# A change to a kernel

A Trainium2 kernel in Tile for eight cores. Each change is traced through the code before it is run; then its result is given, and at the end why.

## The inputs

From the reference program:

~~~python
kernel_name = 'mk_adaln_d1_jaxref_r4_555c22'
~~~

The reference program's inputs, by name, type and shape, before any split over the cores:

~~~text
L0_attn_x: bfloat16 [4, 512, 512]
L0_attn_Wq: bfloat16 [512, 2048]
L0_attn_bq: bfloat16 [2048]
L0_attn_Wk: bfloat16 [512, 2048]
L0_attn_bk: bfloat16 [2048]
L0_attn_Wv: bfloat16 [512, 2048]
L0_attn_bv: bfloat16 [2048]
L0_attn_Wo: bfloat16 [2048, 512]
L0_attn_bo: bfloat16 [512]
L0_ffn_gate_weight: bfloat16 [8, 512]
L0_ffn_w_gate: bfloat16 [8, 352, 512]
L0_ffn_w_up: bfloat16 [8, 352, 512]
L0_ffn_w_down: bfloat16 [8, 512, 352]
L0_ffn_sw_gate: bfloat16 [704, 512]
L0_ffn_sw_up: bfloat16 [704, 512]
L0_ffn_sw_down: bfloat16 [512, 704]
L0_c: bfloat16 [4, 512]
L0_wmod: bfloat16 [512, 3072]
~~~

## The kernel

This version passes the check below.

~~~python
from contextlib import ExitStack
import concourse.bass as bass
from concourse import mybir
from concourse.libnrt import PhysicalAddress, get_dma_mask_from_physical, logical_to_physical_core_id
BF = mybir.dt.bfloat16
F32 = mybir.dt.float32
I32 = mybir.dt.int32
ACT = mybir.ActivationFunctionType
ALU = mybir.AluOpType
AX = mybir.AxisListType
PSUM = bass.MemoryType.PSUM
ALL = [list(range(8))]
MESH = ("core_a", "core_b", "hbm")
P = 128
def phys_of(arm, rank):
    lg = arm.logical - arm.logical % 8 + rank
    return logical_to_physical_core_id(lg, arm.node_id_4, trn_type="TRN2")
def route(arm, rank):
    phys = phys_of(arm, rank)
    pa = PhysicalAddress.from_phys(phys, node_id=arm.node_id_4)
    return dict(pid=pa.pnc, routing_id=pa.rid, dma_engine_mask=get_dma_mask_from_physical(arm.pa.phys, phys))
def engines(arm, src, dst):
    return bin(get_dma_mask_from_physical(phys_of(arm, src), phys_of(arm, dst))).count("1")
def input_shard_spec():
    return {
        "L0_attn_x": (("core_a", "core_b"), None, None),
        "L0_c": (("core_a", "core_b"), None),
        "L0_attn_Wq": (None, "hbm"),
        "L0_attn_bq": ("hbm",),
        "L0_attn_Wk": (None, "hbm"),
        "L0_attn_bk": ("hbm",),
        "L0_attn_Wv": (None, "hbm"),
        "L0_attn_bv": ("hbm",),
        "L0_ffn_w_gate": (MESH, None, None),
        "L0_ffn_w_up": (MESH, None, None),
        "L0_ffn_w_down": (MESH, None, None),
        "L0_ffn_sw_gate": (MESH, None),
        "L0_ffn_sw_up": (MESH, None),
        "L0_ffn_sw_down": (None, MESH),
    }
def kernel(tc, ins, outs):
    nc = tc.nc
    out = outs[0]
    x_d = ins["L0_attn_x"]
    wq_d, wk_d, wv_d, wo_d = (ins["L0_attn_" + k] for k in ("Wq", "Wk", "Wv", "Wo"))
    bq_d, bk_d, bv_d, bo_d = (ins["L0_attn_" + k] for k in ("bq", "bk", "bv", "bo"))
    gw_d = ins["L0_ffn_gate_weight"]
    wmod_d, c_d = ins["L0_wmod"], ins["L0_c"]
    pid_s = nc.sync.partition_id()
    pid_v = nc.vector.partition_id()
    pid_g = nc.gpsimd.partition_id()
    SC = 1.0 / (128.0 ** 0.5)
    with ExitStack() as top:
        top.enter_context(tc.manual_schedule())
        pool = lambda name, bufs=1, **k: top.enter_context(tc.tile_pool(name=name, bufs=bufs, **k))
        per = pool("per")
        dram = pool("drm", space=bass.MemoryType.DRAM)
        w8 = pool("w8")
        xpool = pool("x2p")
        bab = pool("bab")
        px_ = pool("pexp", bufs=3)
        sp = pool("small", bufs=8)
        dp = pool("diag", bufs=2)
        pA = pool("pA", bufs=3, space=PSUM)
        pT = pool("pT", bufs=2, space=PSUM)
        pO = pool("pO", bufs=2, space=PSUM)
        pY = pool("pY", bufs=1, space=PSUM)
        gu = [[per.tile([P, 8, 2, 440], BF, name="gu%d%d" % (a, z)) for z in range(2)] for a in range(2)]
        wd = per.tile([P, 8, 3, 512], BF, name="wd")
        wdr = dram.tile([8, 56, 512], BF, name="wdr")
        recd = dram.tile([4, 512, 512], BF, name="recd")
        wdc = per.tile([112, 4, 512], BF, name="wdc")
        ident = per.tile([P, P], BF, name="ident")
        maskb = per.tile([P, 512], BF, name="maskb")
        gab = per.tile([P, 512], F32, name="gab")
        gbb = per.tile([P, 512], F32, name="gbb")
        modc = per.tile([P, 16], F32, name="modc")
        gwT = per.tile([P, 4, 8], BF, name="gwT")
        sc2 = per.tile([P, 4, 2], BF, name="sc2")
        mh = per.tile([P, 1], F32, name="mh")
        mh2 = per.tile([P, 2], F32, name="mh2")
        kT = per.tile([P, 8, 512], BF, name="kT")
        vv = per.tile([P, 4, 1024], BF, name="vv")
        kTp = per.tile([P, 8, 512], BF, name="kTp")
        vvp = per.tile([P, 4, 1024], BF, name="vvp")
        qT = per.tile([P, 16, 32, 8], BF, name="qT")
        oT = per.tile([P, 16, 256], BF, name="oT")
        xp = per.tile([P, 2, 512], BF, name="xp")
        bor = per.tile([1, 512], BF, name="bor")
        one1 = per.tile([1, P], BF, name="one1")
        cxs = ExitStack()
        class Unit:
            def __init__(self, pr, u):
                self.pr, self.u = pr, u
                self.kk, self.vv = (kT, vv) if pr < 4 else (kTp, vvp)
                self.ib = 1 if u else 0
                self.heads = (2 * pr, 2 * pr + 1) if u == 0 else (2 * pr + u - 1,)
                self.nz = len(self.heads)
                self.w = 512 if u else 256
            def logits(self, heat):
                w = self.w
                self.s = s = pA.tile([P, 512], F32, name="s", tag="a")
                for _ in range(heat):
                    nc.tensor.matmul(s[:], lhsT=ident[:], rhs=maskb[:], start=True, stop=True)
                for z, h in enumerate(self.heads):
                    nc.tensor.matmul(s[:, z * w:(z + 1) * w], lhsT=qT[:, h, self.ib * 16:(self.ib + 1) * 16, :].rearrange("p a b -> p (a b)"),
                                     rhs=self.kk[:, h % 8, 0:w], start=True, stop=True)
            def rowmax(self):
                self.nm = sp.tile([P, 2], F32, name="nm", tag="nm")
                w = self.w
                for z in range(self.nz):
                    x = self.s[:, z * w:(z + 1) * w]
                    nc.vector.tensor_tensor_reduce(out=x, in0=x, in1=maskb[:, 512 - w:512], scale=-1.0, scalar=3e38, op0=ALU.add, op1=ALU.min,
                                                   accum_out=self.nm[:, z:z + 1])
            def exps(self):
                self.sm = sp.tile([P, 2], F32, name="sm", tag="sm")
                self.p = px_.tile([P, 512], BF, name="p", tag="p")
                w = self.w
                for z in range(self.nz):
                    nc.scalar.activation(self.p[:, z * w:(z + 1) * w], self.s[:, z * w:(z + 1) * w], ACT.Exp, scale=-1.0, bias=self.nm[:, z:z + 1], accum_out=self.sm[:, z:z + 1])
            def recip(self):
                self.rs = sp.tile([P, 2], F32, name="rs", tag="rs")
                nc.vector.reciprocal(self.rs[:, 0:self.nz], self.sm[:, 0:self.nz])
            def diag(self):
                self.dg = dp.tile([P, 2, P], BF, name="dg", tag="dg")
                for z in range(self.nz):
                    nc.vector.tensor_scalar(out=self.dg[:, z, :], in0=ident[:], scalar1=self.rs[:, z:z + 1], scalar2=None, op0=ALU.mult)
            def turn(self):
                self.t = pT.tile([P, 4, P], F32, name="t", tag="t")
                for q in range(4):
                    nc.tensor.matmul(self.t[:, q, :], lhsT=self.p[:, q * P:(q + 1) * P], rhs=self.dg[:, q * P // self.w, :], start=True, stop=True)
            def turned(self, k):
                self.ts = px_.tile([P, 4, P], BF, name="ts", tag="ts")
                if k % 2 == 0 or k > 13 and k % 3:
                    nc.scalar.copy(self.ts[:], self.t[:])
                else:
                    nc.vector.tensor_copy(self.ts[:], self.t[:])
            def values(self):
                nsb = self.w // P
                if self.u < 2:
                    Unit.o = pO.tile([P, 2, P], F32, name="o", tag="o")
                for z, h in enumerate(self.heads):
                    for sb in range(nsb):
                        nc.tensor.matmul(Unit.o[:, h % 2, :], lhsT=self.vv[:, sb, (h % 8) * P:(h % 8 + 1) * P], rhs=self.ts[:, z * nsb + sb, :],
                                         start=(sb == 0), stop=(sb == nsb - 1))
            def valued(self):
                if self.u != 1:
                    nc.scalar.copy(oT[:, 2 * self.pr:2 * self.pr + 2, self.ib * P:(self.ib + 1) * P], Unit.o[:])
        with ExitStack() as ph1:
            ppool = lambda name, bufs=1, **k: ph1.enter_context(tc.tile_pool(name=name, bufs=bufs, **k))
            b4 = ppool("b4")
            e = ppool("early")
            cT = e.tile([P, 4], BF, name="cT")
            with nc.allow_non_contiguous_dma(reason="small"):
                nc.scalar.dma_start(out=cT[:], in_=c_d[0].rearrange("(n p) -> p n", p=P))
                bkc = e.tile([P, 8], BF, name="bkc")
                bqc = e.tile([P, 8], BF, name="bqc")
            xs = bab.tile([P, 4, 512], BF, name="xs", tag="bA")
            xv = x_d[0].rearrange("(n p) d -> p n d", p=P)
            for z in range(2):
                nc.sync.dma_start(out=xs[:, 2 * z:2 * z + 2, :], in_=xv[:, 2 * z:2 * z + 2, :])
            wmv = wmod_d.rearrange("(n p) f -> p n f", p=P)
            def load_wm(g, tag):
                w = (bab if tag == "bB" else b4).tile([P, 4, 512], BF, name="wm%d" % g, tag=tag)
                nc.sync.dma_start(out=w[:], in_=wmv[:, :, g * 512:(g + 1) * 512])
                return w
            wm0 = load_wm(0, "bB")
            wm1 = load_wm(1, "bC")
            with nc.allow_non_contiguous_dma(reason="small"):
                nc.sync.dma_start(out=bkc[:], in_=bk_d.rearrange("(n p) -> p n", p=P))
            wk = w8.tile([P, 4, 1024], BF, name="wk", tag="wA")
            wv = w8.tile([P, 4, 1024], BF, name="wv", tag="wB")
            wq = w8.tile([P, 4, 1024], BF, name="wq", tag="wC")
            nc.sync.dma_start(out=wk[:], in_=wk_d.rearrange("(n p) f -> p n f", p=P))
            nc.sync.dma_start(out=wv[:], in_=wv_d.rearrange("(n p) f -> p n f", p=P))
            nc.gpsimd.memset(ident[:], 0.0)
            nc.gpsimd.affine_select(out=ident[:], in_=ident[:], compare_op=ALU.not_equal, fill=1.0, base=0,
                                    pattern=[[-1, P]], channel_multiplier=1)
            nc.gpsimd.memset(mh[:], -0.5)
            nc.gpsimd.memset(maskb[:, 0:256], 0.0)
            nc.gpsimd.memset(mh2[:, 0:1], -0.25)
            nc.gpsimd.memset(mh2[:, 1:2], -0.5)
            nc.gpsimd.memset(one1[:], 1.0)
            it = e.tile([P, 1], I32, name="it")
            it2 = e.tile([P, 1], I32, name="it2")
            nc.gpsimd.iota(it[:], pattern=[[0, 1]], base=0, channel_multiplier=1)
            si = e.tile([P, 256], BF, name="si")
            nc.gpsimd.iota(si[:], pattern=[[1, 256]], base=0, channel_multiplier=0, allow_small_or_imprecise_dtypes=True)
            zero = qT[:, 0:2].rearrange("p a b c -> p (a b c)")
            nc.vector.memset(zero, 0.0)
            heat = pY.tile([P, 512], F32, name="heat", tag="y")
            def warm(n):
                for _ in range(n):
                    nc.tensor.matmul(heat[:], lhsT=zero[:, 0:P], rhs=zero, start=True, stop=True)
            warm(10)
            cf = e.tile([P, 4], F32, name="cf")
            ce = e.tile([P, 4], F32, name="ce")
            stats = e.tile([P, 4, 6], F32, name="stats")
            mv = e.tile([P, 4, 2], F32, name="mv")
            rstd = e.tile([P, 4], F32, name="rstd")
            xn = b4.tile([P, 4, 512], BF, name="xn", tag="bD")
            hT = e.tile([P, 4, 512], BF, name="hT")
            def mod_cols(w, slot, plus1):
                ps = pO.tile([P, 4], F32, name="pmc", tag="o")
                for m in range(4):
                    for k in range(4):
                        for q in range(2):
                            nc.tensor.matmul(ps[:, m:m + 1], lhsT=w[:, k, m * P:(m + 1) * P], rhs=sc2[:, k, q:q + 1],
                                             start=(k == 0 and q == 0), stop=(k == 3 and q == 1))
                def evac():
                    nc.vector.tensor_scalar(out=modc[:, slot * 4:slot * 4 + 4], in0=ps[:], scalar1=0.5, scalar2=plus1, op0=ALU.mult, op1=ALU.add)
                return evac
            def mod_rows(w, dst, half, sg, ps):
                for k in range(4):
                    for q in range(2):
                        nc.tensor.matmul(ps[:], lhsT=sc2[:, k, q:q + 1].to_broadcast([P, P]), rhs=w[:, k, :], start=(k == 0 and q == 0), stop=(k == 3 and q == 1))
                    if k == 1:
                        yield
                nc.vector.tensor_scalar(out=sg, in0=ps[:], scalar1=0.0, scalar2=0.5, op0=ALU.is_ge, op1=ALU.subtract)
                nc.scalar.activation(dst[:], ps[:], ACT.Abs, scale=half)
                yield
                nc.scalar.activation(dst[:], dst[:], ACT.Relu, bias=mh2[:, int(half == 1.0):int(half == 1.0) + 1])
                yield
                nc.vector.scalar_tensor_tensor(out=dst[:], in0=dst[:], scalar=0.5 * half, in1=sg, op0=ALU.add, op1=ALU.mult)
                yield
            if True:
                nc.scalar.activation(ce[:], cT[:], ACT.Tanh, scale=0.5)
                silu = [lambda: nc.vector.scalar_tensor_tensor(out=cf[:], in0=ce[:], scalar=1.0, in1=cT[:], op0=ALU.add, op1=ALU.mult),
                        lambda: nc.vector.tensor_copy(sc2[:, :, 0], cf[:]),
                        lambda: nc.vector.tensor_sub(sc2[:, :, 1], cf[:], sc2[:, :, 0])]
                for z in range(2):
                    for n in (2 * z, 2 * z + 1):
                        nc.vector.bn_stats(out=stats[:, n, :], in_=xs[:, n, :])
                        if n < 3:
                            silu[n]()
                    for n in (2 * z, 2 * z + 1):
                        nc.vector.bn_aggr(out=mv[:, n, :], in_=stats[:, n, :])
                    zz = slice(2 * z, 2 * z + 2)
                    nc.vector.tensor_scalar(out=rstd[:, zz], in0=mv[:, zz, 1], scalar1=1e-5, scalar2=None, op0=ALU.add)
                    nc.gpsimd.tensor_tensor(out=rstd[:, zz], in0=rstd[:, zz], in1=mh[:].to_broadcast([P, 2]), op=ALU.pow)
                warm(6)
                ev = [mod_cols(wm0, 0, 0.0)]
                warm(2)
                ev.append(mod_cols(wm1, 1, 1.0))
                for n in range(4):
                    nc.vector.tensor_scalar(out=xn[:, n, :], in0=xs[:, n, :], scalar1=mv[:, n, 0:1], scalar2=rstd[:, n:n + 1],
                                            op0=ALU.subtract, op1=ALU.mult)
                    if n > 1:
                        ev[n - 2]()
                for hc in range(4):
                    tp = (pT if hc < 2 else pA).tile([P, 512], BF, name="tp", tag="t" if hc < 2 else "a")
                    for n in range(4):
                        nc.tensor.transpose(tp[:, n * P:(n + 1) * P], xn[:, n, hc * P:(hc + 1) * P], ident[:])
                    if hc % 2:
                        nc.vector.tensor_scalar(out=hT[:, hc, :], in0=tp[:], scalar1=modc[:, 4 + hc:5 + hc], scalar2=modc[:, hc:hc + 1],
                                                op0=ALU.mult, op1=ALU.add)
                    else:
                        nc.scalar.activation(hT[:, hc, :], tp[:], ACT.Identity, bias=modc[:, hc:hc + 1], scale=modc[:, 4 + hc:5 + hc])
                nc.vector.tensor_scalar(out=it2[:], in0=it[:], scalar1=3, scalar2=3, op0=ALU.arith_shift_right, op1=ALU.logical_shift_left)
                tf = e.tile([P, 2], F32, name="tf")
                nc.vector.tensor_tensor(out=it2[:], in0=it2[:], in1=it[:], op=ALU.add)
                nc.vector.tensor_copy(tf[:, 0:1], it2[:])
                nc.vector.tensor_scalar(out=tf[:, 1:2], in0=tf[:, 0:1], scalar1=8.0, scalar2=None, op0=ALU.add)
                tj = e.tile([P, 1], F32, name="tj")
                nc.vector.tensor_copy(tj[:], tf[:, bass.ds(pid_v % 2, 1)])
                nc.vector.tensor_scalar(out=maskb[:, 256:512], in0=si[:], scalar1=tj[:], scalar2=-1e30, op0=ALU.is_gt, op1=ALU.mult)
                with nc.allow_non_contiguous_dma(reason="small"):
                    nc.gpsimd.dma_start(out=bqc[:], in_=bq_d.rearrange("(n p) -> p n", p=P))
                bvb = e.tile([P, 1024], BF, name="bvb")
                nc.gpsimd.dma_start(out=bvb[:], in_=bv_d.rearrange("(o f) -> o f", o=1).to_broadcast([P, 1024]))
                bkf = e.tile([P, 8], F32, name="bkf")
                bqf = e.tile([P, 8], F32, name="bqf")
                bqs = e.tile([P, 8], F32, name="bqs")
                nc.vector.tensor_copy(bkf[:], bkc[:])
                nc.vector.tensor_copy(bqf[:], bqc[:])
                nc.vector.tensor_scalar(out=bqs[:], in0=bqc[:], scalar1=SC, scalar2=None, op0=ALU.mult)
            hTr = e.tile([P, 2, 4, 256], BF, name="hTr")
            jg = pid_g % 2
            nc.gpsimd.tensor_copy(hTr[:, 0], hT[:, :, bass.ds(jg * 256, 256)])
            nc.gpsimd.tensor_copy(hTr[:, 1], hT[:, :, bass.ds(256 - jg * 256, 256)])
            raws = []
            for a in range(2):
                wr, ws = ins["L0_ffn_" + ("w_gate", "w_up")[a]], ins["L0_ffn_" + ("sw_gate", "sw_up")[a]]
                raw = bab.tile([P, 4, 512], BF, name="raw%d" % a, tag="b" + "AB"[a])
                raws.append(raw)
                nc.sync.dma_start(out=raw[:, 0:2, :], in_=wr[0, 0:256].rearrange("(n p) h -> p n h", p=P))
                nc.sync.dma_start(out=raw[0:96, 2, :], in_=wr[0, 256:352])
                nc.sync.dma_start(out=raw[96:128, 2, :], in_=ws[0:32])
                nc.sync.dma_start(out=raw[0:56, 3, :], in_=ws[32:88])
            rawd = b4.tile([P, 4, 512], BF, name="rawd", tag="bC")
            nc.sync.dma_start(out=rawd[:, :, 0:352], in_=ins["L0_ffn_w_down"][0].rearrange("(n p) f -> p n f", p=P))
            nc.sync.dma_start(out=rawd[:, :, 352:440], in_=ins["L0_ffn_sw_down"].rearrange("(n p) f -> p n f", p=P))
            nc.sync.dma_start(out=wq[:], in_=wq_d.rearrange("(n p) f -> p n f", p=P))
            gwr = e.tile([8, 512], BF, name="gwr")
            nc.gpsimd.dma_start(out=gwr[:], in_=gw_d[:, :])
            nc.gpsimd.dma_start(out=bor[:], in_=bo_d.rearrange("(o f) -> o f", o=1))
            xr = x_d[0].rearrange("(i r z) d -> i r z d", i=2, r=16)
            for ib in range(2):
                nc.sync.dma_start(out=xp[:, ib, :], in_=xr[ib][:, bass.ds((pid_s % 2) * 8, 8), :])
            cx = cxs.enter_context(tc.collective(
                replica_groups=ALL, sems=9,
                shared_outs=[kTp[:], vvp[:], wd[:], wdr[:]] + [gu[a][z][:] for a in range(2) for z in range(2)]))
            def swap(i, dst, src):
                for arm in tc.SwitchCoreId([mybir.EngineType.Pool]):
                    to = route(arm, (arm.logical % 8) ^ 1)
                    cx.remote_dma(dst[:].rearrange("p a b -> p (a b)"), src[:].rearrange("p a b -> p (a b)"), remote_sem=cx.sems[i], **to)
            for h in range(8):
                ps = pA.tile([P, 512], F32, name="pk", tag="a")
                for k in range(4):
                    nc.tensor.matmul(ps[:], lhsT=wk[:, k, h * P:(h + 1) * P], rhs=hT[:, k, :], start=(k == 0), stop=(k == 3))
                nc.scalar.activation(kT[:, h, :], ps[:], ACT.Identity, bias=bkf[:, h:h + 1])
            wov = wo_d.rearrange("(z n p) f -> z p n f", p=P, z=2)
            wo0 = w8.tile([P, 8, 512], BF, name="wo0", tag="wA")
            nc.sync.dma_start(out=wo0[:], in_=wov[bass.ds(pid_s % 2, 1)].squeeze(0))
            swap(0, kTp, kT)
            waits = []
            def gather_gu(hz, mg, si_):
                for a in range(2):
                    tp = pT.tile([P, 2, 512], BF, name="tp2", tag="t")
                    for z in range(2):
                        for n in range(4):
                            w = 128 if n < 3 else 56
                            nc.tensor.transpose(tp[:, z, n * P:n * P + w], raws[a][0:w, n, (2 * hz + z) * P:(2 * hz + z + 1) * P], ident[0:w, 0:w])
                    if a:
                        nc.vector.tensor_copy(mg[:, 2 * a:2 * a + 2], tp[:, :, 0:440])
                    else:
                        nc.scalar.copy(mg[:, 2 * a:2 * a + 2], tp[:, :, 0:440])
                    inc = cx.remote_dma_broadcast_einops(gu[a][hz][:].rearrange("p r k f -> p r (k f)"), mg[:, 2 * a:2 * a + 2].rearrange("p k f -> p (k f)"),
                                                         remote_sem=cx.sems[si_ + a], repeat="R p f -> S p R f")
                    waits.append((cx.sems[si_ + a], inc, gu[a][hz][:]))
            mgu0 = b4.tile([P, 4, 440], BF, name="mgu0", tag="bD")
            gather_gu(0, mgu0, 2)
            for n in range(4):
                for cc in range(2):
                    ps = pA.tile([P, 512], F32, name="pv", tag="a")
                    for k in range(4):
                        nc.tensor.matmul(ps[:], lhsT=hT[:, k, n * P:(n + 1) * P], rhs=wv[:, k, cc * 512:(cc + 1) * 512], start=(k == 0), stop=(k == 3))
                    nc.vector.tensor_tensor(out=vv[:, n, cc * 512:(cc + 1) * 512], in0=ps[:], in1=bvb[:, cc * 512:(cc + 1) * 512], op=ALU.add)
            swap(1, vvp, vv)
            mgu1 = xpool.tile([P, 4, 440], BF, name="mgu1", tag="x2")
            gather_gu(1, mgu1, 4)
            wo1 = [bab.tile([P, 4, 512], BF, name="wo1%d" % z, tag="b" + "AB"[z]) for z in range(2)]
            wov1 = wov[bass.ds((pid_s + 1) % 2, 1)].squeeze(0)
            for z in range(2):
                nc.sync.dma_start(out=wo1[z][:], in_=wov1[:, 4 * z:4 * z + 4, :])
            wo = [wo0[:, h, :] for h in range(8)] + [wo1[h // 4][:, h % 4, :] for h in range(8)]
            mdw = w8.tile([P, 8, 512], BF, name="mdw", tag="wB")
            md = mdw[:, 0:4]
            nc.sync.dma_start(out=mdw[:, 4:8, :], in_=wmv[:, :, 4 * 512:5 * 512])
            wm4 = mdw[:, 4:8]
            wm3 = load_wm(3, "bD")
            def queries(half):
                for c2 in range(4):
                    ps = (pY if half else pA).tile([P, 2, 8, 32], F32, name="pq", tag="y" if half else "a")
                    for z in range(2):
                        cb = 2 * c2 + z
                        for k in range(4):
                            nc.tensor.matmul(ps[:, z].rearrange("p a b -> p (a b)"), lhsT=wq[:, k, cb * P:(cb + 1) * P], rhs=hTr[:, half, k, :],
                                             start=(k == 0), stop=(k == 3))
                    dst = qT[:, half * 8:half * 8 + 8]
                    for z in range(2):
                        cb = 2 * c2 + z
                        if c2 % 2:
                            nc.vector.tensor_scalar(out=dst[:, :, :, cb], in0=ps[:, z], scalar1=bqf[:, cb:cb + 1], scalar2=SC, op0=ALU.add, op1=ALU.mult)
                        else:
                            nc.scalar.activation(dst[:, :, :, cb], ps[:, z], ACT.Identity, bias=bqs[:, cb:cb + 1], scale=SC)
                    yield
            for _ in queries(0):
                pass
            def rest():
                for n in range(4):
                    w = 128 if n < 3 else 56
                    tp = pT.tile([P, 512], BF, name="tp3", tag="t")
                    for z in range(4):
                        nc.tensor.transpose(tp[0:w, z * P:(z + 1) * P], rawd[:, z, n * P:n * P + w], ident[:])
                    if n % 2 == 0:
                        nc.vector.tensor_copy(md[0:w, n, :], tp[0:w, :])
                    else:
                        nc.scalar.copy(md[0:w, n, :], tp[0:w, :])
                    if n % 2:
                        yield
                wm2 = load_wm(2, "bC")
                yield from queries(1)
                for arm in tc.SwitchCoreId([mybir.EngineType.Pool]):
                    n = bin(route(arm, (arm.logical % 8) ^ 1)["dma_engine_mask"]).count("1")
                    for i, dst in enumerate((kTp, vvp)):
                        cx.wait_inc(cx.sems[i], n, acquire=[dst[:]])
                inc = cx.remote_dma_broadcast_einops(wd[:].rearrange("p r a f -> p r (a f)"), md[:, 0:3, :].rearrange("p a f -> p (a f)"), remote_sem=cx.sems[6], repeat="R p f -> S p R f")
                waits.append((cx.sems[6], inc, wd[:]))
                inc = cx.remote_dma_broadcast_einops(wdr[:], md[0:56, 3, :], remote_sem=cx.sems[7], repeat="R p f -> S R p f")
                waits.append((cx.sems[7], inc, wdr[:]))
                tp = pY.tile([P, 4, 8], BF, name="tpg", tag="y")
                for k in range(4):
                    nc.tensor.transpose(tp[:, k, :], gwr[:, k * P:(k + 1) * P], ident[0:8, 0:8])
                nc.vector.tensor_copy(gwT[:], tp[:])
                yield
                yield from mod_rows(wm2, gab, 1.0, e.tile([P, 512], BF, name="sg")[:], pY.tile([P, 512], F32, name="pmr", tag="y"))
                mod_cols(wm3, 2, 0.0)()
                yield
                mod_cols(wm4, 3, 1.0)()
                yield
            units = [Unit(pr, 0) for pr in range(4)] + [Unit(pr, u) for pr in range(2) for u in (1, 2)]
            units += [Unit(pr, 0) for pr in range(4, 8)] + [Unit(pr, u) for pr in range(2, 8) for u in (1, 2)]
            NU = len(units)
            def step(k):
                at = lambda i: units[i] if 0 <= i < NU else None
                if at(k + 3):
                    at(k + 3).logits(2 if k in (2, 3) else int(k in (4, 5, 6, 7) or k > 12))
                if at(k + 1):
                    at(k + 1).recip()
                if at(k + 2):
                    at(k + 2).exps()
                if at(k + 3):
                    at(k + 3).rowmax()
                if at(k - 1):
                    at(k - 1).values()
                if at(k):
                    at(k).turn()
                if at(k + 1):
                    at(k + 1).diag()
                if at(k - 1):
                    at(k - 1).valued()
                if at(k):
                    at(k).turned(k)
            fill = rest()
            HALF = 13
            def project(acc, ib, heads):
                for h in heads:
                    nc.tensor.matmul(acc[:], lhsT=oT[:, h, ib * P:(ib + 1) * P], rhs=wo[h], start=(h == 0), stop=False)
                if 15 in heads:
                    nc.tensor.matmul(acc[:], lhsT=one1[:], rhs=bor[:], start=False, stop=True)
            acc0 = None
            for k in range(-3, HALF + 1):
                if k < 0:
                    next(fill, None)
                step(k)
                if k >= 0:
                    next(fill, None)
                if k >= 6:
                    if acc0 is None:
                        acc0 = pY.tile([P, 512], F32, name="acc0", tag="y")
                    project(acc0, 0, (2 * k - 12, 2 * k - 11))
            for _ in fill:
                pass
        wm5 = w8.tile([P, 4, 512], BF, name="wm5", tag="wC")
        nc.sync.dma_start(out=wm5[:], in_=wmv[:, :, 5 * 512:6 * 512])
        for z, src in enumerate((kT, vv)):
            nc.sync.dma_start(out=recd[2 * z:2 * z + 2].rearrange("b t f -> (b t f)").rearrange("(p f) -> p f", p=P),
                              in_=src[:].rearrange("p a f -> p (a f)"))
        with ExitStack() as ph3:
            ppool = lambda name, bufs=1, **k: ph3.enter_context(tc.tile_pool(name=name, bufs=bufs, reuse_waits="tile", **k))
            F = ppool("ffn")
            g1 = ppool("g1", bufs=3)
            gl = ppool("gl", bufs=29)
            x2 = xpool.tile([P, 2, 512], F32, name="x2", tag="x2")
            guc = F.tile([P, 4, 2, 4, 2, 56], BF, name="guc")
            stats = F.tile([P, 2, 6], F32, name="st2")
            mv = F.tile([P, 2, 2], F32, name="mv2")
            rstd = F.tile([P, 2], F32, name="rstd2")
            xn = F.tile([P, 2, 512], BF, name="xn2")
            h2 = F.tile([P, 4, 256], BF, name="h2")
            cwb = F.tile([P, 2, 8, P], BF, name="cwb")
            def head(ib):
                acc = acc0
                if ib:
                    acc = pA.tile([P, 512], F32, name="acc", tag="a")
                    for h in range(0, 16, 4):
                        project(acc, ib, range(h, h + 4))
                        yield
                nc.vector.tensor_tensor(out=x2[:, ib, :], in0=acc[:], in1=gab[:], op=ALU.mult)
                if ib:
                    yield
                nc.gpsimd.tensor_tensor(out=x2[:, ib, :], in0=x2[:, ib, :], in1=xp[:, ib, :], op=ALU.add)
                yield
                nc.vector.bn_stats(out=stats[:, ib, :], in_=x2[:, ib, :])
                yield
                nc.vector.bn_aggr(out=mv[:, ib, :], in_=stats[:, ib, :])
                nc.vector.tensor_scalar(out=rstd[:, ib:ib + 1], in0=mv[:, ib, 1:2], scalar1=1e-5, scalar2=None, op0=ALU.add)
                nc.gpsimd.tensor_tensor(out=rstd[:, ib:ib + 1], in0=rstd[:, ib:ib + 1], in1=mh[:], op=ALU.pow)
                yield
                nc.vector.tensor_scalar(out=xn[:, ib, :], in0=x2[:, ib, :], scalar1=mv[:, ib, 0:1], scalar2=rstd[:, ib:ib + 1],
                                        op0=ALU.subtract, op1=ALU.mult)
                yield
                if ib:
                    yield
                    yield
                for q in range(2):
                    tp = pT.tile([P, 2, P], BF, name="tph", tag="t")
                    for z in range(2):
                        nc.tensor.transpose(tp[:, z, :], xn[:, ib, (2 * q + z) * P:(2 * q + z + 1) * P], ident[:])
                    for z in range(2):
                        hc = 2 * q + z
                        dst = h2[:, hc, ib * P:(ib + 1) * P]
                        if q:
                            nc.vector.tensor_scalar(out=dst, in0=tp[:, z, :], scalar1=modc[:, 12 + hc:13 + hc], scalar2=modc[:, 8 + hc:9 + hc],
                                                    op0=ALU.mult, op1=ALU.add)
                        else:
                            nc.scalar.activation(dst, tp[:, z, :], ACT.Identity, bias=modc[:, 8 + hc:9 + hc], scale=modc[:, 12 + hc:13 + hc])
                yield
                lg = pT.tile([P, 8], F32, name="lg", tag="t")
                for k in range(4):
                    nc.tensor.matmul(lg[:], lhsT=h2[:, k, ib * P:(ib + 1) * P], rhs=gwT[:, k, :], start=(k == 0), stop=(k == 3))
                T = lambda nm, w, dt=F32: F.tile([P, w], dt, name="%s%d" % (nm, ib))
                pr_, nmx, zs, top8, sel, cw = T("prb", 8), T("nmx", 1), T("zs", 1), T("top8", 8), T("sel", 8), T("cw", 8, BF)
                nc.vector.tensor_reduce(out=nmx[:], in_=lg[:], axis=AX.X, op=ALU.max, negate=True)
                nc.scalar.activation(pr_[:], lg[:], ACT.Exp, bias=nmx[:], accum_out=zs[:])
                yield
                nc.vector.reciprocal(zs[:], zs[:])
                nc.vector.tensor_scalar(out=pr_[:], in0=pr_[:], scalar1=zs[:], scalar2=None, op0=ALU.mult)
                if ib:
                    yield
                nc.vector.max(out=top8[:], in_=pr_[:])
                nc.vector.scalar_tensor_tensor(out=sel[:], in0=pr_[:], scalar=top8[:, 1:2], in1=pr_[:], op0=ALU.is_ge, op1=ALU.mult)
                nc.vector.tensor_scalar(out=zs[:], in0=top8[:, 0:1], scalar1=top8[:, 1:2], scalar2=1e-20, op0=ALU.add, op1=ALU.add)
                if ib:
                    yield
                nc.vector.reciprocal(zs[:], zs[:])
                nc.vector.tensor_scalar(out=cw[:], in0=sel[:], scalar1=zs[:], scalar2=None, op0=ALU.mult)
                yield
                if ib:
                    yield
                for q in range(2):
                    cps = pT.tile([P, 4, P], F32, name="cps", tag="t")
                    for z in range(4):
                        nc.tensor.matmul(cps[:, z, :], lhsT=cw[:, 4 * q + z:4 * q + z + 1].to_broadcast([P, P]), rhs=ident[:], start=True, stop=True)
                    nc.scalar.copy(cwb[:, ib, 4 * q:4 * q + 4, :], cps[:])
                yield
            chunks = [(a, 3) for a in range(4)] + [(r, k) for r in range(8) for k in range(3)]
            NC_ = len(chunks)
            def hidden(ib, idx):
                r, k = chunks[idx]
                M = 128 if k < 3 else 112
                hidden.n += 1
                wide = hidden.wide and hidden.n % 5 > 2
                ps = ((pT if ib else pO) if wide else pA).tile([P, 2, P], F32, name="gup", tag=("t" if ib else "o") if wide else "a")
                for a in range(2):
                    for hc in range(4):
                        if k < 3:
                            w = gu[a][hc // 2][:, r, hc % 2, k * P:(k + 1) * P]
                        else:
                            w = guc[:, r, a, hc].rearrange("p a b -> p (a b)")
                        nc.tensor.matmul(ps[0:M, a, :], lhsT=w, rhs=h2[:, hc, ib * P:(ib + 1) * P], start=(hc == 0), stop=(hc == 3))
                s = g1.tile([P, P], F32, name="sil", tag="sil")
                nc.scalar.activation(s[0:M, :], ps[0:M, 0, :], ACT.Tanh, scale=0.5)
                nc.vector.scalar_tensor_tensor(out=s[0:M, :], in0=s[0:M, :], scalar=1.0, in1=ps[0:M, 0, :], op0=ALU.add, op1=ALU.mult)
                g = gl.tile([P, P], BF, name="gg", tag="gg")
                def product():
                    nc.vector.tensor_tensor(out=g[0:M, :], in0=ps[0:M, 1, :], in1=s[0:M, :], op=ALU.mult)
                    if k < 3:
                        n = 128 if k < 2 else 96
                        nc.gpsimd.tensor_tensor(out=g[0:n, :], in0=g[0:n, :], in1=cwb[0:n, ib, r, :], op=ALU.mult)
                if hidden.last:
                    hidden.last()
                hidden.last = product
                return g
            hidden.last, hidden.n, hidden.wide = None, 0, False
            def down(y, idx, g, c0, c1):
                r, k = chunks[idx]
                M = 128 if k < 3 else 112
                nc.tensor.matmul(y[:, 0:c1 - c0], lhsT=g[0:M, :], rhs=wd[:, r, k, c0:c1] if k < 3 else wdc[:, r, c0:c1],
                                 start=(idx == 0), stop=(idx == NC_ - 1))
            pend = []
            y0 = pY.tile([P, 512], F32, name="y0", tag="y")
            def chunk0(lag):
                if chunk0.next < NC_:
                    pend.append((chunk0.next, hidden(0, chunk0.next)))
                    chunk0.next += 1
                while len(pend) > lag:
                    idx, g = pend.pop(0)
                    down(y0, idx, g, 0, 512)
            chunk0.next = 0
            h0 = head(0)
            h1 = head(1)
            LAG = 6
            next(h0)
            for sem, inc, dst in waits[0:4]:
                cx.wait_inc(sem, inc, acquire=[dst])
            def gucs():
                for a in range(2):
                    for z in range(2):
                        for par in range(2):
                            nc.gpsimd.tensor_copy(guc[:, :, a, 2 * z:2 * z + 2, par, :],
                                                  gu[a][z][:].rearrange("p (r b) k f -> p r b k f", b=2)[:, :, par, :, 384:440])
                            if par:
                                yield
            gc = gucs()
            for k in range(HALF + 1, NU + 1):
                step(k)
                next(h0, 0)
                next(gc, 0)
                if k == HALF + 3:
                    for sem, inc, dst in waits[4:]:
                        cx.wait_inc(sem, inc, acquire=[dst])
                    for q in range(2):
                        nc.gpsimd.dma_start(out=wdc[q * 56:(q + 1) * 56, :, :], in_=wdr[:].rearrange("(a b) p f -> b p a f", b=2)[q])
                if k >= HALF + 6:
                    chunk0(8)
            cxs.close()
            hidden.wide = True
            while next(h0, 0) is None or next(h1, 0) is None:
                chunk0(LAG)
            gbm = mod_rows(wm5, gbb, 0.5, kT[:, 0, :], pO.tile([P, 512], F32, name="pmr", tag="o"))
            while chunk0.next < NC_:
                next(gbm, 0)
                chunk0(LAG)
            ov = out.rearrange("b (i t) h -> i b t h", i=2)
            rv = recd[:].rearrange("b (i t) h -> i b t h", i=2)
            recv = recd[:].rearrange("b (i r j c) h -> b i r j c h", i=2, r=16, j=2)
            ob = w8.tile([P, 2, 512], BF, name="ob", tag="wC")
            with tc.collective(replica_groups=ALL, shared_outs=[recd[:]], sems=3) as cc:
                def send(i, ib, c0, c1, y):
                    w = c1 - c0
                    nc.vector.tensor_tensor(out=gab[:, c0:c1], in0=y[:, 0:w], in1=gbb[:, c0:c1], op=ALU.mult)
                    (nc.vector if ib else nc.gpsimd).tensor_tensor(out=ob[:, ib, c0:c1], in0=gab[:, c0:c1], in1=x2[:, ib, c0:c1], op=ALU.add)
                    for arm in tc.SwitchCoreId([mybir.EngineType.Pool]):
                        me = arm.logical % 8
                        cc.remote_dma(recv[me // 2, ib, :, me % 2, :, c0:c1], ob[:, ib, c0:c1], remote_sem=cc.sems[i], **route(arm, 0))
                        if me == 0:
                            cc.wait_inc(cc.sems[i], sum(engines(arm, r, 0) for r in range(8)), acquire=[rv[ib][:, :, c0:c1]])
                def store(ib, c0, c1):
                    nc.sync.dma_start(out=ov[ib][:, :, c0:c1], in_=rv[ib][:, :, c0:c1])
                ya = pO.tile([P, 256], F32, name="ya", tag="o")
                yb = pO.tile([P, 256], F32, name="yb", tag="o")
                gs = []
                done = 0
                for idx in range(NC_):
                    gs.append(hidden(1, idx))
                    if pend:
                        chunk0(max(0, len(pend) - 1))
                        if not pend:
                            send(0, 0, 0, 512, y0)
                    else:
                        for _ in range(2):
                            if done < idx - 4:
                                down(ya, done, gs[done], 0, 256)
                                done += 1
                hidden.last()
                early = 5
                for idx in range(early):
                    down(yb, idx, gs[idx], 256, 512)
                while done < NC_:
                    down(ya, done, gs[done], 0, 256)
                    done += 1
                store(0, 0, 512)
                send(1, 1, 0, 256, ya)
                for idx in range(early, NC_):
                    down(yb, idx, gs[idx], 256, 512)
                store(1, 0, 256)
                send(2, 1, 256, 512, yb)
                store(1, 256, 512)
~~~

## The check

Each version is built for the chip and then run in the instruction-level simulator with its race detector on. The run must end, and the outputs must be finite and agree with the reference within bounds. A version can fail by a data race, a semaphore race, a deadlock, NaN or inf, wrong values, a read of memory that it has not written, or a refusal by the build. The simulator fills memory that was never written with NaN and refuses most reads of bytes that still belong to an earlier tile. Tile gives a tile its slot at its first write; tiles of one tag take their slots in the order in which the code first writes them, while other ready work may be reordered; a deadlock over slots is found when the kernel is built.

## Change 1, to the kernel above

~~~diff
--- before.py
+++ after.py
@@ -124,24 +124,31 @@
             def diag(self):
                 self.dg = dp.tile([P, 2, P], BF, name="dg", tag="dg")
                 for z in range(self.nz):
-                    nc.vector.tensor_scalar(out=self.dg[:, z, :], in0=ident[:], scalar1=self.rs[:, z:z + 1], scalar2=None, op0=ALU.mult)
+                    nc.gpsimd.tensor_scalar(out=self.dg[:, z, :], in0=ident[:], scalar1=self.rs[:, z:z + 1], scalar2=None, op0=ALU.mult)
             def turn(self):
                 self.t = pT.tile([P, 4, P], F32, name="t", tag="t")
-                for q in range(4):
-                    nc.tensor.matmul(self.t[:, q, :], lhsT=self.p[:, q * P:(q + 1) * P], rhs=self.dg[:, q * P // self.w, :], start=True, stop=True)
+                for q, f in self.blocks():
+                    nc.tensor.matmul(self.t[:, q, f:P], lhsT=self.p[:, q * P:(q + 1) * P], rhs=self.dg[:, q * P // self.w, f:P], start=True, stop=True)
+            def blocks(self):
+                return [(q, 64 if (q + 1) * P % self.w == 0 else 0) for q in range(4)]
             def turned(self, k):
                 self.ts = px_.tile([P, 4, P], BF, name="ts", tag="ts")
                 if k % 2 == 0 or k > 13 and k % 3:
-                    nc.scalar.copy(self.ts[:], self.t[:])
+                    copy = nc.scalar.copy
                 else:
-                    nc.vector.tensor_copy(self.ts[:], self.t[:])
+                    copy = nc.vector.tensor_copy
+                if self.w == 256:
+                    copy(self.ts[:], self.t[:])
+                else:
+                    copy(self.ts[:], self.t[:])
             def values(self):
                 nsb = self.w // P
                 if self.u < 2:
                     Unit.o = pO.tile([P, 2, P], F32, name="o", tag="o")
                 for z, h in enumerate(self.heads):
                     for sb in range(nsb):
-                        nc.tensor.matmul(Unit.o[:, h % 2, :], lhsT=self.vv[:, sb, (h % 8) * P:(h % 8 + 1) * P], rhs=self.ts[:, z * nsb + sb, :],
+                        f = 64 if sb == nsb - 1 else 0
+                        nc.tensor.matmul(Unit.o[:, h % 2, f:P], lhsT=self.vv[:, sb, (h % 8) * P:(h % 8 + 1) * P], rhs=self.ts[:, z * nsb + sb, f:P],
                                          start=(sb == 0), stop=(sb == nsb - 1))
             def valued(self):
                 if self.u != 1:
~~~

### Trace

1. The diff, hunk by hunk.
 - `diag`: `nc.vector.tensor_scalar` becomes `nc.gpsimd.tensor_scalar`. It touches `dg` (pool `dp`, 2 buffers), `ident` and `rs`, all in SBUF.
 - `turn`: the loop runs over `self.blocks()`. The output becomes `self.t[:, q, f:P]` and the moving operand `self.dg[:, ..., f:P]`. It touches PSUM pool `pT`, tag "t".
 - `blocks`: new, yields `(q, f)` with f = 64 for the last key block of each head, otherwise 0.
 - `turned`: a `copy` variable is chosen, then an `if self.w == 256` whose two arms are both `copy(self.ts[:], self.t[:])`.
 - `values`: the last `sb` of each head uses columns `f:P` of `Unit.o` and of `ts`.

2. `diag` on Pool. The operands are `ident` (bf16, SBUF), `rs` (fp32 `[P, 1]` slice, SBUF) and `dg` (bf16, SBUF). The Trainium skill's GPSIMD page bars PSUM from this engine, and none of these is PSUM. Each Q7 core works on its own 16 partitions. `ident` was written by Pool much earlier, and `rs` is written by VectorE's `reciprocal`, a tracked dependency. The operation is elementwise, so each core reads only its own partitions. Legality closes here.

3. Can moving `diag` onto Pool's queue make a cycle with the remote waits there?
 - In `rest()`, Pool meets `cx.wait_inc(cx.sems[i], n, ...)` for `kTp` and `vvp`. Diags after it in program order stand behind it.
 - What satisfies it is the partner's `swap(0, ...)` and `swap(1, ...)`. Both are issued on Pool before the unit loop, and they depend on `kT` and `vv`, not on any `dg`.
 - `waits[0:4]` come from `gather_gu`, also before the loop.
 - `waits[4:]` come from the broadcasts of `md`, issued in `rest()` right after the swap waits. Their sources are the `tp3` transposes, finished by k=-2.

 Every send precedes, on each core's Pool queue, the wait that needs it, and no send needs a diag that is behind a wait it feeds. No cycle.

4. Is skipping queries 0 to 63 in the last block right mathematically?
 - The query position p maps to `it2 = ((p >> 3) << 3) + p`, that is 16·(p // 8) + p % 8, plus 8 for odd cores.
 - For p = 63 that is 56 + 63 = 119, plus 8 at most 127. For p = 64 it is 128.
 - The mask is `si > tj` times -1e30. For w=256 the last block holds keys 128 to 255, all masked for p below 64.
 - For w=512 the mask slice is `maskb[:, 0:512]`, zero in its first half. Block 3 is relative keys 128 to 255 of the second half, masked for the same p.

 The probabilities there are zero, so leaving them out of the sum changes no value.

5. `values` accumulation. For w=256, nsb=2: sb=0 writes `Unit.o[:, h % 2, 0:128]` with start, and sb=1 adds to columns 64:128 only. For w=512, nsb=4: sb=0,1,2 cover 0:128 and sb=3 covers 64:128. Columns 0:64 receive everything but the zero terms. The skill's PSUM page says `last_mm` has no observable effect, so columns 0:64 lacking the stop flag do no harm to the sum. Every column of `Unit.o` that `valued` copies was written by sb=0. This part is sound.

6. `blocks` by hand.
 - w=256 (u=0): (q+1)·128 % 256 is 128, 0, 128, 0. So f = 0, 64, 0, 64.
 - w=512 (u=1 or 2): the remainder is 128, 256, 384, 0. So f = 0, 0, 0, 64.

 `turn` therefore writes, for u=0, `t[:, 0, 0:128]`, `t[:, 1, 64:128]`, `t[:, 2, 0:128]`, `t[:, 3, 64:128]`. Not written are `t[:, 1, 0:64]` (bytes 512 to 767 of the bank) and `t[:, 3, 0:64]` (bytes 1536 to 1791). For u=1,2 only `t[:, 3, 0:64]` is left out.

7. Does `turned` avoid those columns? Its branch on `self.w == 256` looks as if it would select the written ranges, but both arms read `copy(self.ts[:], self.t[:])`, the full `[P, 4, P]`. The read covers columns 0:64 of blocks 1 and 3. Does anything else write them in this tile? `self.t` is a fresh `pT.tile` per call, and only the matmuls in `turn` write it. With start=True a matmul clears bits over the bank, but not data, as the PSUM page states; nothing is zeroed. The columns hold whatever was in the slot.

8. First occurrence. `units[0]` is `Unit(0, 0)`, and `step(0)` calls its `turn` and then `turned(0)`, which uses `nc.scalar.copy`.
 - Tag "t" tiles before it: `tp` for hc=0,1, then four `tp2`, then four `tp3` (two at k=-3, two at k=-2).
 - With two slots, this `t` takes a slot that has held `tp`, `tp2` and `tp3`. Those bytes belong to earlier tiles. `tp2` is 2048 bytes per partition, its copied range within each 1024 being 440 of 512 elements.
 - Bytes 512 to 767 and 1536 to 1791 lie inside elements 256 to 383 of each half, which `tp2` wrote and which the new `t` never does.

 The check refuses such a read. Middle trips such as `units[4]` (w=512) repeat it for block 3, and so does the last unit.

9. Could the unread part of the result excuse it? `values` reads `ts[:, ..., f:P]`, so the stale columns copied into `ts` never reach `Unit.o`, and no output value is wrong. The fault is the copy's own read of PSUM, which the simulator judges at the access whatever becomes of the data.

10. Weighing. The Pool move, the mask arithmetic and the narrowed accumulation all hold. The full-width copy in `turned` reads 64 columns per masked block that this tile never wrote, in every unit, on every core and every schedule, first at `step(0)`. NaN on the way is less likely to be reported, because the slot was used by earlier tiles. The forecast is a refused read of another tile's bytes.

Verdict before the run: it reads memory that it has not written, or goes out of bounds (chance of passing: 3 in 100).

### Result

The version read memory that it had not written, or went out of bounds.

~~~text
concourse.bass_interp.WorkerFailure: Worker process crashed during simulation: 2 (exit code 1), 5 (exit code 1), 7 (exit code 1)
Worker 2 raised RuntimeError: Attempt to read data for psum tensor t_1683 (id: 41) accessed memory that's potentially conflicting with
- tp2_1529 (line 326, id: 26)
- tp3_1603 (line 380, id: 32)
- tp3_1627 (line 380, id: 36)
caused by RuntimeError: i
~~~

## Trying a fix

Steps 7 and 8 found this: `t_1683` (id 41) is the `t` whose full-width copy also reads bytes left by `tp2_1529`, `tp3_1603` and `tp3_1627`. The message is cut at "i". Both arms in `turned` must copy only what `turn` writes, so that the narrowing stays.

~~~diff
--- before.py
+++ after.py
@@ -139,7 +139,11 @@
                     copy = nc.vector.tensor_copy
                 if self.w == 256:
-                    copy(self.ts[:], self.t[:])
+                    tsv = self.ts[:].rearrange("p (a b) c -> p a b c", b=2)
+                    tv = self.t[:].rearrange("p (a b) c -> p a b c", b=2)
+                    copy(tsv[:, :, 0, :], tv[:, :, 0, :])
+                    copy(tsv[:, :, 1, 64:P], tv[:, :, 1, 64:P])
                 else:
-                    copy(self.ts[:], self.t[:])
+                    copy(self.ts[:, 0:3, :], self.t[:, 0:3, :])
+                    copy(self.ts[:, 3, 64:P], self.t[:, 3, 64:P])
             def values(self):
                 nsb = self.w // P
~~~

For `w == 256` the copies read blocks 0 and 2 whole and columns 64 to 127 of blocks 1 and 3; for 512, blocks 0 to 2 whole and the same half of block 3. These are exactly the columns `turn` writes and `values` reads. No tile is added. The first failure may hide a complaint about columns 0 to 63 of `Unit.o`, whose accumulation ends without a stop flag, or about `diag` on Pool; both look sound, so a pass is likely. Chance of passing: 85 in 100.

The patched version passed the check.

The run confirms that copying only what `turn` writes removes the refused read. It cures the fault and adds no ordering between engines. The patched version was not run on a chip. It gives up the single copy per unit: each `turned` now issues two. The Pool `diag` and the 64-column skip stay, though no run tested either alone. The code shows no other reader of the gaps that needs mending.

## Why change 1 failed

The deciding rule is the check's: the simulator refuses most reads of bytes that still belong to an earlier tile, this copy's among them, whether or not anything uses the data afterwards. Before the change, the four matmuls in `turn` wrote all 128 columns of every block, so the full-width copy in `turned` met only bytes of its own tile.

Only the checker objects. By the code, `values` of the failing version read `f:P` alone, so the stale columns in `ts` reached no output on a chip either (not run).

The trace in hindsight. The forecast of the trace was right. Step 7 decided it by noticing that the two arms are the same full copy; step 6 supplied the unwritten ranges, and its remainders and byte ranges recount correctly. Step 8's ten earlier "t" tiles also recount.

Step 3 is false where it says "Diags after it in program order stand behind it". `cx.wait_inc` by default executes nothing and holds no engine; later uses of the `acquire=` buffers wait, and `diag` uses neither `kTp` nor `vvp`. Its conclusion of no cycle stands. The patched version passed with `diag` still on `nc.gpsimd` and the 64-column skip kept, which bears out both together in the simulator.

To carry over. When a change narrows the writes to a PSUM tile, compare the written ranges with each later read of that tile, reading both arms of any new branch; a full-width copy is refused even if nothing uses the extra columns.
